# A change to a kernel

A Trainium2 kernel in raw Bass. Each change is traced through the code before it is run; then its result is given, and at the end why.

## The inputs

From the reference program:

~~~python
kernel_name = 'mk_seq_preln_d1_jaxref_r4_ad0c8f'
~~~

The reference program's inputs, by name, type and shape:

~~~text
L0_attn_x: float32 [4, 1024, 512]
L0_attn_W_xproj: float32 [96, 512]
L0_attn_W_dt: float32 [512, 64]
L0_attn_b_dt: float32 [512]
L0_attn_A_log: float32 [512, 16]
L0_attn_D_param: float32 [512]
L0_ffn_w_fc: float32 [2048, 512]
L0_ffn_w_proj: float32 [512, 2048]
~~~

## The kernel

This version passes the check below. Parts that the changes do not touch are left out, as marked.

~~~python
from contextlib import ExitStack
import concourse.bass as bass
from concourse import mybir
ALU = mybir.AluOpType
ACT = mybir.ActivationFunctionType
AX = mybir.AxisListType
F32 = mybir.dt.float32
F16 = mybir.dt.float16
P = 128
LN_EPS = 1e-5
BIT_EPS = 1e-6
QB = 128.0
def build(nc, x, wx_t, wdt_t, b_dt, a_log, d_param, w_pieces, out):
    B, L, D = x.shape
    NS = a_log.shape[2]
    R = wdt_t.shape[0]
    WP, _, F = w_pieces.shape
    ND = D // P
    CH = 512
    NT = CH // P
    HALVES = L // CH
    STEPS = NS * ND
    FC = F // P
    NB = F // 512
    TILES = B * L // P
    XRING = 4
    CG = 4
    BEHIND = 3
    LAG = 3
    DVE_U, DVE_SOFT, DVE_W = 5, 42, 20
    POOL_RSTD, POOL_DU = 4, 50
    PE_U, PE_DC, PE_B, PE_Z, PE_DU = [8, 10, 12, 14], 18, 20, [24, 26, 28, 30], [55, 57, 59, 61]
    ACT_SOFT = 36
    xc = x.rearrange("b l d -> (b l) d").rearrange("(c a p) d -> p c a d", p=P, a=NT)
    oc = out.rearrange("b l d -> (b l) d").rearrange("(i p) d -> p i d", p=P)
    x1_dram = nc.dram_tensor("x1_dram", (B * L, D), F32).ap()
    x1c = x1_dram.rearrange("(c a p) d -> p c a d", p=P, a=NT)
    x1i = x1_dram.rearrange("(i p) d -> p i d", p=P)
    c_dram = nc.dram_tensor("c_dram", (B * HALVES, NS, CH), F32).ap()
    with ExitStack() as ctx:
        def sb(name, shape, dt=F32):
            return ctx.enter_context(nc.sbuf_tensor(name, shape, dt))
        def ps(name, shape, dt=F32):
            return ctx.enter_context(nc.psum_tensor(name, shape, dt))
        def sem(name):
            return ctx.enter_context(nc.semaphore(name))
        ident = sb("ident", [P, P])
        ones = sb("ones", [P, P])
        diag_d = sb("diag_d", [P, ND, P])
        wx = sb("wx", [P, ND, R + 2 * NS])
        wdt = sb("wdt", [R, D])
        bdt = sb("bdt", [P, ND])
        dpar = sb("dpar", [P, ND])
        neg_a = sb("neg_a", [P, ND, NS])
        w = sb("w", [P, WP, F], F16)
        wsum = sb("wsum", [P, WP])
        gam = sb("gam", [P, 2])
        thr = sb("thr", [P, WP])
        nthr = sb("nthr", [P, WP])
        mhalf = sb("mhalf", [P, 4])
        ln_eps = sb("ln_eps", [P, 4])
        bit_eps = sb("bit_eps", [P, 1])
        inv_f = sb("inv_f", [P, 1])
        gsum = sb("gsum", [P, 2])
        spare = sb("spare", [P, 1])
        xa = sb("xa", [P, NT, D])
        xb = sb("xb", [P, NT, D])
        s1 = sb("s1", [P, NT * D])
        raw = sb("raw", [P, F])
        ut = sb("ut", [P, ND, CH])
        delta = sb("delta", [P, 2, ND, CH])
        dut = sb("dut", [P, 2, NT, D])
        s2 = [dut[:, k].rearrange("p a d -> p (a d)") for k in range(2)]
        dc = sb("dc", [R + NS, CH])
        bt = sb("bt", [P, 2, NT, NS])
        bs = sb("bs", [P, 2, NT, D])
        da = sb("da", [P, 4, CH])
        hh = sb("hh", [P, 4, CH])
        pp = sb("pp", [P, 4, CH])
        hst = sb("hst", [P, STEPS])
        st6 = sb("st6", [P, NT, 6])
        mv = sb("mv", [P, NT, 2])
        rs = sb("rs", [P, NT])
        cb = sb("cb", [P, CG, NS // CG * CH])
        y = ps("y", [P, NT, 512])
        dbu = ps("dbu", [P, 2, 512])
        aux = ps("aux", [P, 2, 512])
        w_in = sem("w_in")
        xa_in = sem("xa_in")
        xb_in = sem("xb_in")
        sum_in = [sem(f"sum_in{k}") for k in range(WP)]
        raw_in = sem("raw_in")
        const_ready = sem("const_ready")
        id_ready = sem("id_ready")
        prep = sem("prep")
        abs_done = [sem(f"abs_done{k}") for k in range(2)]
        gam_psum = sem("gam_psum")
        gam_ready = sem("gam_ready")
        below_done = sem("below_done")
        tern_done = sem("tern_done")
        mv_ready = sem("mv_ready")
        bn_ready = sem("bn_ready")
        ve_ready = sem("ve_ready")
        rs_ready = sem("rs_ready")
        u_ready = sem("u_ready")
        aux_full = sem("aux_full")
        aux_free = sem("aux_free")
        c_stored = sem("c_stored")
        cb_in = [sem(f"cb_in{k}") for k in range(CG)]
        absz_ready = sem("absz_ready")
        e_ready = sem("e_ready")
        l_ready = sem("l_ready")
        dchain = sem("dchain")
        du_ready = sem("du_ready")
        skip_done = sem("skip_done")
        bs_ready = sem("bs_ready")
        btr_done = sem("btr_done")
        exp_ready = sem("exp_ready")
        scan_done = sem("scan_done")
        prod_done = sem("prod_done")
        rtr_done = sem("rtr_done")
        x1_added = sem("x1_added")
        x1_out = sem("x1_out")
        state_saved = sem("state_saved")
        AUXN = 14
        BTR0, SCAN0, PROD0, RTR0, AUX0 = 8, 4, 4, 4, 2
        def chunk(b, h):
            return b * HALVES + h
        def carry_wait(value):
            if not isinstance(value, int):
                nc.vector.tensor_copy(spare[:, :], ones[:, 0:1])
        def batches(eng, batch):
            with eng.Fori(0, B - 1) as b:
                batch(b, True)
            batch(B - 1, False)
        with nc.Block() as block:
            @block.sync
            def _(sp):
                sp.dma_start(xa[:, :, :], xc[:, 0]).then_inc(xa_in, 16)
                sp.dma_start(wx[:, :, :], wx_t.rearrange("(a p) e -> p a e", p=P)).then_inc(w_in, 16)
                sp.dma_start(wdt[:, :], wdt_t).then_inc(w_in, 16)
                sp.dma_start(bdt[:, :], b_dt).then_inc(w_in, 16)
                sp.dma_start(dpar[:, :], d_param).then_inc(w_in, 16)
                sp.dma_start(neg_a[:, :, :], a_log).then_inc(w_in, 16)
                for k in range(WP):
                    if k >= CG:
                        sp.wait_ge(abs_done[0], k - CG + 1)
                    sp.dma_start(cb[:, k % CG, :], w_pieces[k]).then_inc(sum_in[k], 16)
                sp.dma_start(xb[:, :, :], xc[:, 0]).then_inc(xb_in, 16)
                sp.wait_ge(u_ready, 1)
                sp.dma_start(xa[:, :, :], xc[:, 1]).then_inc(xa_in, 16)
                def store_c(c):
                    sp.wait_ge(aux_free, c * AUXN + (AUX0 + 5))
                    sp.dma_start(c_dram[bass.ds(c, 1)].rearrange("o n t -> (o n) t"), dc[R:R + NS, :]).then_inc(c_stored, 16)
                    sp.wait_ge(c_stored, c * 16 + 16)
                def spread_c(c, g):
                    rows = c_dram[bass.ds(c, 1), g * (NS // CG):(g + 1) * (NS // CG), :]
                    sp.dma_start(cb[:, g, :], rows.rearrange("o n t -> (o n t)").partition_broadcast(P)).then_inc(cb_in[g], 16)
                store_c(0)
                sp.wait_ge(abs_done[1], WP - CG)
                for g in range(CG):
                    spread_c(0, g)
                def batch(b, more):
                    for h in range(HALVES):
                        c = chunk(b, h)
                        nxt = h + 1 < HALVES or more
                        sp.wait_ge(tern_done, c * NT + NT)
                        sp.dma_start(raw[:, :], w_pieces[bass.ds(c, 1)].rearrange("o p f -> (o p) f")).then_inc(raw_in, 16)
                        if more:
                            sp.wait_ge(u_ready, c + 2)
                            sp.dma_start(xa[:, :, :], xc[:, bass.ds(c + 2, 1)]).then_inc(xa_in, 16)
                        if nxt:
                            store_c(c + 1)
                            for g in range(CG):
                                sp.wait_ge(prod_done, c * STEPS + (PROD0 + (g + 1) * STEPS // CG))
                                spread_c(c + 1, g)
                        sp.wait_ge(x1_added, c + 2)
                        sp.dma_start(x1c[:, bass.ds(c, 1)], xb[:, :, :]).then_inc(x1_out, 16)
                        if nxt:
                            sp.wait_ge(x1_out, c * 16 + 16)
                            sp.dma_start(xb[:, :, :], xc[:, bass.ds(c + 1, 1)]).then_inc(xb_in, 16)
                batches(sp, batch)
                sp.wait_ge(x1_out, 16 * B * HALVES)
            @block.gpsimd
            def _(pool):
                nc.gpsimd.memset(ident[:, :], 0.0).then_inc(id_ready, 1)
                nc.gpsimd.memset(ones[:, :], 1.0).then_inc(id_ready, 1)
                nc.gpsimd.memset(mhalf[:, :], -0.5).then_inc(const_ready, 1)
                nc.gpsimd.memset(ln_eps[:, :], LN_EPS).then_inc(const_ready, 1)
                nc.gpsimd.memset(bit_eps[:, :], BIT_EPS).then_inc(const_ready, 1)
                nc.gpsimd.memset(inv_f[:, :], 1.0 / F).then_inc(const_ready, 1)
                pool.wait_ge(id_ready, 2)
                nc.gpsimd.affine_select(out=ident[:, :], in_=ident[:, :], compare_op=ALU.not_equal, fill=1.0,
                                        base=0, pattern=[[-1, P]], channel_multiplier=1).then_inc(id_ready, 1)
                pool.wait_ge(const_ready, 4)
                def rstd(c):
                    pool.wait_ge(mv_ready, c + 1)
                    nc.gpsimd.tensor_tensor(rs[:, :], mv[:, :, 1], ln_eps[:, :], ALU.add).then_inc(ve_ready, 1)
                    pool.wait_ge(ve_ready, c + 1)
                    nc.gpsimd.tensor_tensor(rs[:, :], rs[:, :], mhalf[:, :], ALU.pow).then_inc(rs_ready, 1)
                def du(c, h, a):
                    pool.wait_ge(dchain, c * 16 + (13 + a))
                    nc.gpsimd.tensor_tensor(s1[:, a * CH:(a + 1) * CH], delta[:, h, a], ut[:, a], ALU.mult).then_inc(du_ready, 1)
                rstd(0)
                for a in range(ND):
                    du(0, 0, a)
                pool.sem_inc(prod_done, PROD0)
                def batch(b, more):
                    for h in range(HALVES):
                        c = chunk(b, h)
                        nxt = h + 1 < HALVES or more
                        for s in range(STEPS):
                            if nxt and s == POOL_RSTD:
                                rstd(c + 1)
                            if nxt and POOL_DU <= s < POOL_DU + ND:
                                du(c + 1, 1 - h, s - POOL_DU)
                            n = s // ND
                            per = NS // CG
                            if s % (ND * per) == 0:
                                pool.wait_ge(cb_in[n // per], c * 16 + 16)
                            pool.wait_ge(scan_done, c * STEPS + (SCAN0 + s + 1))
                            pool.wait_ge(rtr_done, c * STEPS + (s + 1))
                            nc.gpsimd.tensor_tensor(pp[:, s % 4], hh[:, s % 4], cb[:, n // per, n % per * CH:(n % per + 1) * CH],
                                                    ALU.mult).then_inc(prod_done, 1)
                batches(pool, batch)
            @block.scalar
            def _(act):
                def magnitudes(k):
                    act.wait_ge(sum_in[k], 16)
                    nc.scalar.activation(w[:, k], cb[:, k % CG, :], ACT.Abs, accum_out=wsum[:, k:k + 1]).then_inc(abs_done[1], 1)
                def evac_ut(c, a):
                    act.wait_ge(skip_done, c + 1)
                    act.wait_ge(aux_full, c * AUXN + (a + 1))
                    nc.scalar.activation(ut[:, a], aux[:, a % 2], ACT.Copy).then_inc(aux_free, 1)
                def evac_dc(c):
                    act.wait_ge(aux_full, c * AUXN + 5)
                    if not isinstance(c, int) or c > 0:
                        act.wait_ge(c_stored, c * 16)
                    nc.scalar.activation(dc[:, :], aux[0:R + NS, 0], ACT.Copy).then_inc(aux_free, 1)
                def evac_bt(c, h):
                    act.wait_ge(aux_full, c * AUXN + 6)
                    nc.scalar.activation(bt[:, h], aux[:, 1, 0:NT * NS].rearrange("p (a n) -> p a n", a=NT),
                                         ACT.Copy).then_inc(aux_free, 1)
                def evac_z(c, h, a):
                    act.wait_ge(aux_full, c * AUXN + (7 + a))
                    nc.scalar.activation(delta[:, h, a], aux[:, a % 2], ACT.Identity, bias=bdt[:, a:a + 1]).then_inc(aux_free, 1)
                def softplus_parts(c, h):
                    act.wait_ge(aux_free, c * AUXN + (AUX0 + 10))
                    nc.scalar.activation(s2[h], delta[:, h].rearrange("p a t -> p (a t)"), ACT.Abs).then_inc(absz_ready, 1)
                    act.wait_ge(absz_ready, c + 1)
                    nc.scalar.activation(s1[:, :], s2[h], ACT.Exp, scale=-1.0).then_inc(e_ready, 1)
                    act.wait_ge(e_ready, c + 1)
                    nc.scalar.activation(s2[h], s1[:, :], ACT.Ln, bias=1.0).then_inc(l_ready, 1)
                def evac_dut(c, h, t):
                    act.wait_ge(aux_full, c * AUXN + (11 + t))
                    nc.scalar.activation(dut[:, h, t], aux[:, t % 2], ACT.Copy).then_inc(aux_free, 1)
                act.sem_inc(aux_free, AUX0)
                for a in range(ND):
                    evac_ut(0, a)
                evac_dc(0)
                evac_bt(0, 0)
                for a in range(ND):
                    evac_z(0, 0, a)
                softplus_parts(0, 0)
                act.wait_ge(w_in, 5 * 16)
                nc.scalar.activation(neg_a[:, :, :], neg_a[:, :, :], ACT.Exp).then_inc(prep, 1)
                for k in range(CG, WP):
                    magnitudes(k)
                for t in range(NT):
                    evac_dut(0, 0, t)
                def batch(b, more):
                    for h in range(HALVES):
                        c = chunk(b, h)
                        nxt = h + 1 < HALVES or more
                        act.wait_ge(aux_free, c * AUXN + (AUX0 + AUXN))
                        for s in range(STEPS):
                            n, a = divmod(s, ND)
                            if nxt:
                                k = s - LAG
                                if k in PE_U:
                                    evac_ut(c + 1, PE_U.index(k))
                                if k == PE_DC:
                                    evac_dc(c + 1)
                                if k == PE_B:
                                    evac_bt(c + 1, 1 - h)
                                if k in PE_Z:
                                    evac_z(c + 1, 1 - h, PE_Z.index(k))
                                if s == ACT_SOFT:
                                    softplus_parts(c + 1, 1 - h)
                                if k in PE_DU:
                                    evac_dut(c + 1, 1 - h, PE_DU.index(k))
                            if a == 0:
                                act.wait_ge(btr_done, c * STEPS + (s + BTR0 - 4))
                                for t in range(NT):
                                    i = nc.scalar.activation(bs[:, n % 2, t], dut[:, h, t], ACT.Copy,
                                                             scale=bt[:, h, t, n:n + 1])
                                i.then_inc(bs_ready, 1)
                            act.wait_ge(scan_done, c * STEPS + (s + 1))
                            nc.scalar.activation(da[:, s % 4], delta[:, h, a], ACT.Exp,
                                                 scale=neg_a[:, a, n:n + 1]).then_inc(exp_ready, 1)
                        if nxt:
                            for k in PE_DU:
                                if k + LAG >= STEPS:
                                    evac_dut(c + 1, 1 - h, PE_DU.index(k))
                act.wait_ge(prep, 2)
                batches(act, batch)
            @block.tensor
            def _(pe):
                pe.sem_inc(rtr_done, RTR0)
                pe.sem_inc(btr_done, BTR0)
                pe.sem_inc(skip_done, 1)
                pe.wait_ge(id_ready, 3)
                def make_ut(c, a):
                    pe.wait_ge(u_ready, c + 1)
                    pe.wait_ge(aux_free, c * AUXN + (a + 1))
                    for t in range(NT):
                        i = nc.tensor.transpose(aux[:, a % 2, t * P:(t + 1) * P],
                                                s1[:, t * D + a * P:t * D + (a + 1) * P], ident[:, :])
                    i.then_inc(aux_full, 1)
                def make_dc(c):
                    pe.wait_ge(aux_free, c * AUXN + (AUX0 + 4))
                    for a in range(ND):
                        i = nc.tensor.matmul(aux[0:R + NS, 0], wx[:, a, 0:R + NS], ut[:, a], start=(a == 0), stop=(a == ND - 1))
                    i.then_inc(aux_full, 1)
                def make_bt(c):
                    pe.wait_ge(aux_free, c * AUXN + (AUX0 + 4))
                    for t in range(NT):
                        for a in range(ND):
                            i = nc.tensor.matmul(aux[:, 1, t * NS:(t + 1) * NS], ut[:, a, t * P:(t + 1) * P],
                                                 wx[:, a, R + NS:R + 2 * NS], start=(a == 0), stop=(a == ND - 1))
                    i.then_inc(aux_full, 1)
                def make_z(c, a):
                    pe.wait_ge(aux_free, c * AUXN + (7 + a))
                    nc.tensor.matmul(aux[:, a % 2], wdt[:, a * P:(a + 1) * P], dc[0:R, :],
                                     start=True, stop=True).then_inc(aux_full, 1)
                def make_dut(c, t):
                    pe.wait_ge(du_ready, c * ND + ND)
                    pe.wait_ge(aux_free, c * AUXN + (11 + t))
                    for a in range(ND):
                        i = nc.tensor.transpose(aux[:, t % 2, a * P:(a + 1) * P],
                                                s1[:, a * CH + t * P:a * CH + (t + 1) * P], ident[:, :])
                    i.then_inc(aux_full, 1)
                for a in range(ND):
                    make_ut(0, a)
                pe.wait_ge(w_in, 5 * 16)
                make_dc(0)
                make_bt(0)
                for a in range(ND):
                    make_z(0, a)
                for t in range(NT):
                    make_dut(0, t)
                pe.wait_ge(abs_done[0], CG)
                pe.wait_ge(abs_done[1], WP - CG)
                nc.tensor.matmul(y[:, 0, 0:WP], ones[:, :], wsum[:, :], start=True, stop=True).then_inc(gam_psum, 1)
                pe.wait_ge(prep, 3)
                pe.wait_ge(gam_ready, 1)
                def batch(b, more):
                    for h in range(HALVES):
                        c = chunk(b, h)
                        nxt = h + 1 < HALVES or more
                        def spread_b(s):
                            n, a = divmod(s, ND)
                            pe.wait_ge(bs_ready, c * NS + (n + 1))
                            pe.wait_ge(scan_done, c * STEPS + (SCAN0 + s - 1))
                            for t in range(NT):
                                i = nc.tensor.transpose(dbu[:, s % 2, t * P:(t + 1) * P],
                                                        bs[:, n % 2, t, a * P:(a + 1) * P], ident[:, :])
                            i.then_inc(btr_done, 1)
                        def skip():
                            pe.wait_ge(x1_added, c + 1)
                            for t in range(NT):
                                for a in range(ND):
                                    i = nc.tensor.matmul(y[:, t, a * P:(a + 1) * P], ut[:, a, t * P:(t + 1) * P],
                                                         diag_d[:, a], start=(a == 0), stop=False, skip_group_check=True)
                            i.then_inc(skip_done, 1)
                        def gather(s):
                            n, a = divmod(s, ND)
                            pe.wait_ge(prod_done, c * STEPS + (PROD0 + s + 1))
                            for t in range(NT):
                                i = nc.tensor.matmul(y[:, t, a * P:(a + 1) * P], pp[:, s % 4, t * P:(t + 1) * P],
                                                     ident[:, :], is_transpose=True, start=False,
                                                     stop=(s == STEPS - 1), skip_group_check=True)
                            i.then_inc(rtr_done, 1)
                        for s in range(STEPS):
                            spread_b(s)
                            if s == 2:
                                skip()
                            if s >= BEHIND:
                                gather(s - BEHIND)
                            if nxt:
                                if s in PE_U:
                                    make_ut(c + 1, PE_U.index(s))
                                if s == PE_DC:
                                    make_dc(c + 1)
                                if s == PE_B:
                                    make_bt(c + 1)
                                if s in PE_Z:
                                    make_z(c + 1, PE_Z.index(s))
                                if s in PE_DU:
                                    make_dut(c + 1, PE_DU.index(s))
                        for s in range(STEPS - BEHIND, STEPS):
                            gather(s)
                batches(pe, batch)
            @block.vector
            def _(dve):
                def stats(c, t):
                    if t == 0:
                        dve.wait_ge(xa_in, c * 16 + 16)
                    i = nc.vector.bn_stats(st6[:, t], xa[:, t])
                    if t == NT - 1:
                        i.then_inc(bn_ready, 1)
                def aggregate(c):
                    dve.wait_ge(bn_ready, c + 1)
                    carry_wait(c)
                    for t in range(NT):
                        i = nc.vector.bn_aggr(mv[:, t], st6[:, t])
                    i.then_inc(mv_ready, 1)
                def normalise(c, t):
                    if t == 0:
                        dve.wait_ge(rs_ready, c + 1)
                        if not isinstance(c, int) or c > 0:
                            dve.wait_ge(aux_full, c * AUXN)
                    i = nc.vector.tensor_scalar(s1[:, t * D:(t + 1) * D], xa[:, t], mv[:, t, 0:1], rs[:, t:t + 1],
                                                ALU.subtract, ALU.mult)
                    if t == NT - 1:
                        i.then_inc(u_ready, 1)
                def softplus(c, h, k):
                    op, a = divmod(k, ND)
                    z = delta[:, h, a]
                    e = s1[:, a * CH:(a + 1) * CH]
                    r = s2[h][:, a * CH:(a + 1) * CH]
                    if op == 0:
                        dve.wait_ge(l_ready, c + 1)
                        i = nc.vector.scalar_tensor_tensor(z, z, 0.0, r, ALU.max, ALU.add)
                    else:
                        dve.wait_ge(dchain, c * 16 + (k - ND + 1))
                    if op == 1:
                        i = nc.vector.tensor_scalar(r, e, 1.0, 1.0, ALU.add, ALU.subtract)
                    if op == 2:
                        i = nc.vector.tensor_tensor(r, e, r, ALU.subtract)
                    if op == 3:
                        i = nc.vector.tensor_tensor(z, z, r, ALU.add)
                    i.then_inc(dchain, 1)
                def ternarise(c, k):
                    q, second = divmod(k, 2)
                    if k == 0:
                        dve.wait_ge(raw_in, c * 16 + 16)
                    r = raw[:, q * CH:(q + 1) * CH]
                    o = w[:, bass.ds(c, 1), q * CH:(q + 1) * CH].rearrange("p o f -> p (o f)")
                    if not second:
                        nc.vector.tensor_scalar(o, r, nthr[:, bass.ds(c, 1)], None, ALU.is_lt).then_inc(below_done, 1)
                    else:
                        dve.wait_ge(below_done, c * NT + (q + 1))
                        nc.vector.scalar_tensor_tensor(o, r, thr[:, bass.ds(c, 1)], o, ALU.is_gt,
                                                       ALU.subtract).then_inc(tern_done, 1)
                for t in range(NT):
                    stats(0, t)
                aggregate(0)
                for t in range(NT):
                    normalise(0, t)
                for k in range(CG):
                    dve.wait_ge(sum_in[k], 16)
                    nc.vector.tensor_reduce(wsum[:, k:k + 1], cb[:, k], AX.X, ALU.add,
                                            apply_absolute_value=True).then_inc(abs_done[0], 1)
                for k in range(16):
                    softplus(0, 0, k)
                dve.wait_ge(prep, 1)
                nc.vector.tensor_scalar(neg_a[:, :, :], neg_a[:, :, :], -1.0, None, ALU.mult).then_inc(prep, 1)
                for a in range(ND):
                    i = nc.vector.tensor_scalar(diag_d[:, a], ident[:, :], dpar[:, a:a + 1], None, ALU.mult)
                i.then_inc(prep, 1)
                dve.wait_ge(gam_psum, 1)
                nc.vector.tensor_reduce(gsum[:, :], y[:, 0, 0:WP].rearrange("p (k q) -> p k q", k=2), AX.X,
                                        ALU.add).then_inc(gam_ready, 1)
                dve.wait_ge(gam_ready, 1)
                nc.vector.tensor_scalar(gam[:, :], gsum[:, :], 1.0 / (D * F), None, ALU.mult).then_inc(gam_ready, 1)
                dve.wait_ge(gam_ready, 2)
                for k in range(WP):
                    i = nc.vector.tensor_scalar(thr[:, k:k + 1], gam[:, k // CG:k // CG + 1], BIT_EPS, 0.5, ALU.add, ALU.mult)
                i.then_inc(gam_ready, 1)
                dve.wait_ge(gam_ready, 3)
                nc.vector.tensor_scalar(nthr[:, :], thr[:, :], -1.0, None, ALU.mult).then_inc(gam_ready, 1)
                dve.wait_ge(gam_ready, 4)
                dve.sem_inc(scan_done, SCAN0)
                dve.sem_inc(x1_added, 1)
                dve.sem_inc(tern_done, NT)
                def batch(b, more):
                    for h in range(HALVES):
                        c = chunk(b, h)
                        nxt = h + 1 < HALVES or more
                        def add_x(cc):
                            dve.wait_ge(xb_in, cc * 16 + 16)
                            dve.wait_ge(rtr_done, cc * STEPS + (RTR0 + STEPS))
                            for t in range(NT):
                                i = nc.vector.tensor_tensor(xb[:, t], y[:, t], xb[:, t], ALU.add)
                            i.then_inc(x1_added, 1)
                        if h > 0:
                            dve.wait_ge(state_saved, b * NS + NS)
                        for s in range(STEPS):
                            n, a = divmod(s, ND)
                            if h > 0 and s == 2:
                                add_x(c - 1)
                            if nxt:
                                if s < 2:
                                    stats(c + 1, 2 * s)
                                    stats(c + 1, 2 * s + 1)
                                if s == 3:
                                    aggregate(c + 1)
                                if DVE_U <= s < DVE_U + 2:
                                    normalise(c + 1, 2 * (s - DVE_U))
                                    normalise(c + 1, 2 * (s - DVE_U) + 1)
                                if DVE_SOFT <= s < DVE_SOFT + 8:
                                    softplus(c + 1, 1 - h, 2 * (s - DVE_SOFT))
                                    softplus(c + 1, 1 - h, 2 * (s - DVE_SOFT) + 1)
                            if DVE_W <= s < DVE_W + 8:
                                ternarise(c, s - DVE_W)
                            if h == 0 and a == 0 and n > 0:
                                dve.wait_ge(state_saved, b * NS + n)
                            dve.wait_ge(exp_ready, c * STEPS + (s + 1))
                            dve.wait_ge(btr_done, c * STEPS + (BTR0 + s + 1))
                            dve.wait_ge(prod_done, c * STEPS + (s + 1))
                            nc.vector.tensor_tensor_scan(hh[:, s % 4], da[:, s % 4], dbu[:, s % 2],
                                                         hst[:, s:s + 1] if h > 0 else 0.0,
                                                         ALU.mult, ALU.add).then_inc(scan_done, 1)
                            if h + 1 < HALVES and a == ND - 1:
                                dve.wait_ge(scan_done, c * STEPS + (SCAN0 + s + 1))
                                nc.vector.tensor_copy(hst[:, n * ND:(n + 1) * ND], hh[:, :, CH - 1]).then_inc(state_saved, 1)
                    add_x(chunk(b, HALVES - 1))
                batches(dve, batch)
# ... lines 530 to 532 left out
        lo = cf[:, 3 * F:4 * F].bitcast(F16).rearrange("p (r f) -> p r f", r=2)
        xt = xb
        xaf = xa[:, :, :].rearrange("p a d -> p (a d)")
        xq = xaf[:, 0:2 * D].rearrange("p (r d) -> p r d", r=2)
# ... lines 537 to 543 left out
        tb = dbu
        ob = aux
        xt_in = [sem(f"xt_in{k}") for k in range(XRING)]
        out_done = sem("out_done")
# ... lines 548 to 565 left out
        HT = FC // 4
        TPT = 1 + HT
        G = 4
        AHEAD = 3
        RES0 = 2
        XMEAN, XVAR, XA, XK, XMAX = range(5)
        HSUM, HNEG, HSQ, HA, HK, HMAX = 5, 9, 10, 11, 12, 13
        RX, QX, SX, RH, SH = 14, 15, 16, 17, 18
        def missed(i):
            return max(0, i - (TILES - AHEAD)) if isinstance(i, int) else 0
        def t_of_x(i):
            return i if isinstance(i, int) and i < AHEAD else (i - AHEAD) * TPT + (AHEAD + HT)
        def t_of_h(i, k):
            return i * TPT + (AHEAD + k - missed(i))
        def bank_of_h(i, j, k):
            return (j * TPT + AHEAD + k - missed(i)) % 2
        def bank_of_x(i, j):
            return (j * TPT + AHEAD + HT) % 2
        with nc.Block() as block:
            def groups(eng, slot):
                with eng.Fori(0, TILES // G - 1) as g:
                    for j in range(G):
                        slot(g * G + j, j, G)
                for j in range(G):
                    slot(TILES - G + j, j, G - 1 - j)
            @block.sync
            def _(sp):
                for i in range(XRING):
                    sp.dma_start(xt[:, i:i + 1], x1i[:, i:i + 1]).then_inc(xt_in[i], 16)
                def slot(i, j, left):
                    sp.wait_ge(res_done, i + (RES0 + 1))
                    sp.dma_start(oc[:, bass.ds(i, 1)], xt[:, j:j + 1]).then_inc(out_done, 16)
                    if not isinstance(i, int):
                        sp.wait_ge(out_done, i * 16 + 16)
                        sp.dma_start(xt[:, j:j + 1], x1i[:, bass.ds(i + XRING, 1)]).then_inc(xt_in[j], 16)
                groups(sp, slot)
                sp.wait_ge(out_done, 16 * TILES)
            @block.gpsimd
            def _(pool):
                count = [0]
                def link(ins, base):
                    count[0] += 1
                    ins.then_inc(pchain, 1)
                    pool.wait_ge(pchain, base + count[0])
                def scale_x(i, j, base, n):
                    count[0] = n
                    var, r, q = (tiny[:, j, k:k + 1] for k in (XVAR, RX, QX))
                    pool.wait_ge(xmax_ready, i + 1)
                    link(nc.gpsimd.tensor_tensor(r, var, ln_eps[:, 0:1], ALU.add), base)
                    link(nc.gpsimd.tensor_tensor(r, r, mhalf[:, 0:1], ALU.pow), base)
                    link(nc.gpsimd.tensor_tensor(q, r, r, ALU.mult), base)
                    link(nc.gpsimd.tensor_tensor(q, q, var, ALU.mult), base)
                    link(nc.gpsimd.tensor_tensor(q, q, bit_eps[:, :], ALU.add), base)
                    link(nc.gpsimd.tensor_tensor(q, q, mhalf[:, 0:1], ALU.pow), base)
                    link(nc.gpsimd.tensor_tensor(r, r, q, ALU.mult), base)
# ... lines 621 to 623 left out
                def scale_h(i, j, base, n):
                    count[0] = n
                    r = tiny[:, j, RH:RH + 1]
                    pool.wait_ge(hmax_ready, i + 1)
                    pool.wait_ge(squared, i + 1)
                    link(nc.gpsimd.tensor_tensor(r, tiny[:, j, HSQ:HSQ + 1], inv_f[:, :], ALU.mult), base)
                    link(nc.gpsimd.tensor_tensor(r, r, bit_eps[:, :], ALU.add), base)
                    link(nc.gpsimd.tensor_tensor(r, r, mhalf[:, 0:1], ALU.pow), base)
                    link(nc.gpsimd.tensor_tensor(r, r, tiny[:, j, HA:HA + 1], ALU.mult), base)
                    nc.gpsimd.tensor_tensor(tiny[:, j, SH:SH + 1], r, gam[:, 1:2], ALU.mult).then_inc(sh_ready, 1)
                    return count[0]
# ... lines 635 to 638 left out
                def slot(i, j, left):
                    base = i * 12 + (n0 - 8 * missed(i))
                    n = 0
                    if left > 0:
                        n = scale_h(i + 1, (j + 1) % G, base, n)
                    if left >= AHEAD:
                        scale_x(i + AHEAD, (j + AHEAD) % G, base, n)
                groups(pool, slot)
            @block.scalar
            def _(act):
                def gelu(i, j, k):
                    if k == 0:
                        act.wait_ge(sx_ready, i + 1)
                    act.wait_ge(z_full, i * NB + (k + 1))
                    nc.scalar.activation(hb[:, j % 2, k * 512:(k + 1) * 512], y[:, k], ACT.Gelu, scale=tiny[:, j, SX:SX + 1],
                                         accum_out=tiny[:, j, HSUM + k:HSUM + k + 1]).then_inc(gelu_done, 1)
                def centre(i, j):
                    t = tiny[:, j]
                    act.wait_ge(gelu_done, i * NB + NB)
                    nc.scalar.activation(t[:, 19:19 + NB], t[:, HSUM:HSUM + NB], ACT.Copy, scale=-1.0 / F,
                                         accum_out=t[:, HNEG:HNEG + 1]).then_inc(mean_done, 1)
                    act.wait_ge(mean_done, i + 1)
                    nc.scalar.activation(hb[:, j % 2], hb[:, j % 2], ACT.Identity, bias=t[:, HNEG:HNEG + 1]).then_inc(centred, 1)
                    act.wait_ge(centred, i + 1)
                    if not isinstance(i, int) or i > 0:
                        act.wait_ge(squared, i)
                    nc.scalar.activation(squares[:, :], hb[:, j % 2], ACT.Square, accum_out=t[:, HSQ:HSQ + 1]).then_inc(squared, 1)
                def hi_x(i, j, bank):
                    act.wait_ge(t_full, t_of_x(i) + 1)
                    nc.scalar.activation(xhi[:, j % 2], tb[:, bank], ACT.Copy).then_inc(hi_done, 1)
                def hi_h(i, j, k):
                    act.wait_ge(t_full, t_of_h(i, k) + 1)
                    nc.scalar.activation(hi[:, j % 2, k * 512:(k + 1) * 512], tb[:, bank_of_h(i, j, k)],
                                         ACT.Copy).then_inc(hi_done, 1)
                hi_x(0, 0, 0)
                hi_x(1, 1, 1)
# ... lines 675 to 681 left out
                def slot(i, j, left):
# ... lines 683 to 692 left out
                    if left >= AHEAD:
                        hi_x(i + AHEAD, j + AHEAD, bank_of_x(i, j))
                groups(act, slot)
            @block.tensor
            def _(pe):
                def z(i, j, k):
                    if k == 0:
                        pe.wait_ge(lo_done, t_of_x(i) + 1)
                        pe.wait_ge(hi_done, t_of_x(i) + 1)
                    if not isinstance(i, int) or i > 0:
                        pe.wait_ge(gelu_done, i * NB + (k + 1 - NB))
                    for v, part in enumerate((xhi, xlo)):
                        for a in range(ND):
                            m = nc.tensor.matmul(y[:, k], part[:, j % 2, a * P:(a + 1) * P], w1[:, a, k * 512:(k + 1) * 512],
                                                 start=(v == 0 and a == 0), stop=(v == 1 and a == ND - 1))
                    m.then_inc(z_full, 1)
                def free_bank(t):
                    pe.wait_ge(hi_done, t - 1)
                    pe.wait_ge(lo_done, t - 1)
                def transpose_x(i, j, bank):
                    pe.wait_ge(xq_ready, i + 1)
                    for a in range(ND):
                        m = nc.tensor.transpose(tb[:, bank, a * P:(a + 1) * P], xq[:, j % 2, a * P:(a + 1) * P], ident[:, :])
                    m.then_inc(t_full, 1)
                def transpose_h(i, j, k):
                    free_bank(t_of_h(i, k))
                    for a in range(4):
                        q = k * 4 + a
                        m = nc.tensor.transpose(tb[:, bank_of_h(i, j, k), a * P:(a + 1) * P],
                                                hb[:, j % 2, q * P:(q + 1) * P], ident[:, :])
                    m.then_inc(t_full, 1)
                def project(i, j, k):
                    pe.wait_ge(hi_done, t_of_h(i, k) + 1)
                    pe.wait_ge(lo_done, t_of_h(i, k) + 1)
                    for v, part in enumerate((hi, lo)):
                        for a in range(4):
                            q = k * 4 + a
                            m = nc.tensor.matmul(ob[:, j % 2], part[:, j % 2, q * P:(q + 1) * P], w2[:, q],
                                                 start=(k == 0 and v == 0 and a == 0), stop=(k == HT - 1 and v == 1 and a == 3))
                    if k == HT - 1:
                        m.then_inc(o_full, 1)
# ... lines 734 to 765 left out
            def _(dve):
                count = [0]
                def link(ins, base, aggregate=False):
                    count[0] += 1
                    ins.then_inc(chain, 1)
                    dve.wait_ge(chain, base + count[0])
                    if aggregate:
                        carry_wait(base)
# ... lines 774 to 803 left out
                def low_part(k, bank, hi_part, lo_part):
                    dve.wait_ge(hi_done, k + 1)
                    nc.vector.scalar_tensor_tensor(lo_part, tb[:, bank], -QB, hi_part, ALU.max, ALU.subtract).then_inc(lo_done, 1)
                dve.sem_inc(res_done, RES0)
                n = quantise_x(0, 0, 0, 0, None)
                n = quantise_x(1, 1, 0, n, None)
# ... lines 810 to 814 left out
                def slot(i, j, left):
# ... lines 816 to 826 left out
                    nc.vector.scalar_tensor_tensor(xt[:, j], ob[:, j % 2], tiny[:, j, SH:SH + 1], xt[:, j],
                                                   ALU.mult, ALU.add).then_inc(res_done, 1)
                    if left >= AHEAD:
                        p = (j + AHEAD) % 2
                        low_part(t_of_x(i + AHEAD), bank_of_x(i, j), xhi[:, p], xlo[:, p])
                groups(dve, slot)
def kernel(L0_attn_x, L0_attn_W_xproj, L0_attn_W_dt, L0_attn_b_dt, L0_attn_A_log, L0_attn_D_param,
# ... lines 834 to 854 left out
    args = [nc.dram_tensor(f"in_{k}", a.shape, mybir.dt.from_np(a.dtype), kind="ExternalInput").ap()
            for k, a in arrays.items()]
    out = nc.dram_tensor("out", arrays["x"].shape, F32, kind="ExternalOutput").ap()
# ... lines 858 to 861 left out
~~~

## The check

Each version is built for the chip and then run in the instruction-level simulator with its race detector on. The run must end, and the outputs must be finite and agree with the reference within bounds. A version can fail by a data race, a semaphore race, a deadlock, NaN or inf, wrong values, a read of memory that it has not written, or a refusal by the build. The simulator fills memory that was never written with NaN and refuses most reads of bytes that still belong to an earlier tile.

## Change 1, to the kernel above

~~~diff
--- before.py
+++ after.py
@@ -26,11 +26,11 @@
     XRING = 4
     CG = 4
     BEHIND = 3
-    LAG = 3
-    DVE_U, DVE_SOFT, DVE_W = 5, 42, 20
-    POOL_RSTD, POOL_DU = 4, 50
-    PE_U, PE_DC, PE_B, PE_Z, PE_DU = [8, 10, 12, 14], 18, 20, [24, 26, 28, 30], [55, 57, 59, 61]
-    ACT_SOFT = 36
+    LAG = 6
+    DVE_U, DVE_SOFT, DVE_W = 7, 38, 12
+    POOL_RSTD, POOL_DU = 5, 46
+    PE_U, PE_DC, PE_B, PE_Z, PE_DU = [9, 11, 13, 15], 18, 20, [22, 24, 26, 28], [50, 52, 54, 56]
+    ACT_SOFT = 37
     xc = x.rearrange("b l d -> (b l) d").rearrange("(c a p) d -> p c a d", p=P, a=NT)
     oc = out.rearrange("b l d -> (b l) d").rearrange("(i p) d -> p i d", p=P)
     x1_dram = nc.dram_tensor("x1_dram", (B * L, D), F32).ap()
@@ -174,7 +174,7 @@
                             for g in range(CG):
                                 sp.wait_ge(prod_done, c * STEPS + (PROD0 + (g + 1) * STEPS // CG))
                                 spread_c(c + 1, g)
-                        sp.wait_ge(x1_added, c + 2)
+                        sp.wait_ge(x1_added, c * NT + 2 * NT)
                         sp.dma_start(x1c[:, bass.ds(c, 1)], xb[:, :, :]).then_inc(x1_out, 16)
                         if nxt:
                             sp.wait_ge(x1_out, c * 16 + 16)
@@ -243,14 +243,20 @@
                                          ACT.Copy).then_inc(aux_free, 1)
                 def evac_z(c, h, a):
                     act.wait_ge(aux_full, c * AUXN + (7 + a))
+                    nc.scalar.activation(s2[h][:, a * CH:(a + 1) * CH], aux[:, a % 2], ACT.Abs,
+                                         bias=bdt[:, a:a + 1]).then_inc(absz_ready, 1)
                     nc.scalar.activation(delta[:, h, a], aux[:, a % 2], ACT.Identity, bias=bdt[:, a:a + 1]).then_inc(aux_free, 1)
-                def softplus_parts(c, h):
-                    act.wait_ge(aux_free, c * AUXN + (AUX0 + 10))
-                    nc.scalar.activation(s2[h], delta[:, h].rearrange("p a t -> p (a t)"), ACT.Abs).then_inc(absz_ready, 1)
-                    act.wait_ge(absz_ready, c + 1)
-                    nc.scalar.activation(s1[:, :], s2[h], ACT.Exp, scale=-1.0).then_inc(e_ready, 1)
-                    act.wait_ge(e_ready, c + 1)
+                def exp_z(c, h, a):
+                    act.wait_ge(absz_ready, c * ND + (a + 1))
+                    nc.scalar.activation(s1[:, a * CH:(a + 1) * CH], s2[h][:, a * CH:(a + 1) * CH], ACT.Exp,
+                                         scale=-1.0).then_inc(e_ready, 1)
+                def log_z(c, h):
+                    act.wait_ge(e_ready, c * ND + ND)
                     nc.scalar.activation(s2[h], s1[:, :], ACT.Ln, bias=1.0).then_inc(l_ready, 1)
+                def scale_b(h, n, t):
+                    i = nc.scalar.activation(bs[:, n % 2, t], dut[:, h, t], ACT.Copy, scale=bt[:, h, t, n:n + 1])
+                    if t == NT - 1:
+                        i.then_inc(bs_ready, 1)
                 def evac_dut(c, h, t):
                     act.wait_ge(aux_full, c * AUXN + (11 + t))
                     nc.scalar.activation(dut[:, h, t], aux[:, t % 2], ACT.Copy).then_inc(aux_free, 1)
@@ -261,7 +267,9 @@
                 evac_bt(0, 0)
                 for a in range(ND):
                     evac_z(0, 0, a)
-                softplus_parts(0, 0)
+                for a in range(ND):
+                    exp_z(0, 0, a)
+                log_z(0, 0)
                 act.wait_ge(w_in, 5 * 16)
                 nc.scalar.activation(neg_a[:, :, :], neg_a[:, :, :], ACT.Exp).then_inc(prep, 1)
                 for k in range(CG, WP):
@@ -285,19 +293,23 @@
                                     evac_bt(c + 1, 1 - h)
                                 if k in PE_Z:
                                     evac_z(c + 1, 1 - h, PE_Z.index(k))
+                                if k - 1 in PE_Z:
+                                    exp_z(c + 1, 1 - h, PE_Z.index(k - 1))
                                 if s == ACT_SOFT:
-                                    softplus_parts(c + 1, 1 - h)
+                                    log_z(c + 1, 1 - h)
                                 if k in PE_DU:
                                     evac_dut(c + 1, 1 - h, PE_DU.index(k))
-                            if a == 0:
-                                act.wait_ge(btr_done, c * STEPS + (s + BTR0 - 4))
+                            if s == 0:
+                                act.wait_ge(btr_done, c * STEPS + (BTR0 - 4))
                                 for t in range(NT):
-                                    i = nc.scalar.activation(bs[:, n % 2, t], dut[:, h, t], ACT.Copy,
-                                                             scale=bt[:, h, t, n:n + 1])
-                                i.then_inc(bs_ready, 1)
+                                    scale_b(h, 0, t)
                             act.wait_ge(scan_done, c * STEPS + (s + 1))
                             nc.scalar.activation(da[:, s % 4], delta[:, h, a], ACT.Exp,
                                                  scale=neg_a[:, a, n:n + 1]).then_inc(exp_ready, 1)
+                            if n + 1 < NS:
+                                if a == 0:
+                                    act.wait_ge(btr_done, c * STEPS + (s + BTR0))
+                                scale_b(h, n + 1, a)
                         if nxt:
                             for k in PE_DU:
                                 if k + LAG >= STEPS:
@@ -367,8 +379,8 @@
                                                         bs[:, n % 2, t, a * P:(a + 1) * P], ident[:, :])
                             i.then_inc(btr_done, 1)
                         def skip():
-                            pe.wait_ge(x1_added, c + 1)
                             for t in range(NT):
+                                pe.wait_ge(x1_added, c * NT + (t + 1))
                                 for a in range(ND):
                                     i = nc.tensor.matmul(y[:, t, a * P:(a + 1) * P], ut[:, a, t * P:(t + 1) * P],
                                                          diag_d[:, a], start=(a == 0), stop=False, skip_group_check=True)
@@ -482,7 +494,7 @@
                 nc.vector.tensor_scalar(nthr[:, :], thr[:, :], -1.0, None, ALU.mult).then_inc(gam_ready, 1)
                 dve.wait_ge(gam_ready, 4)
                 dve.sem_inc(scan_done, SCAN0)
-                dve.sem_inc(x1_added, 1)
+                dve.sem_inc(x1_added, NT)
                 dve.sem_inc(tern_done, NT)
                 def batch(b, more):
                     for h in range(HALVES):
@@ -492,8 +504,7 @@
                             dve.wait_ge(xb_in, cc * 16 + 16)
                             dve.wait_ge(rtr_done, cc * STEPS + (RTR0 + STEPS))
                             for t in range(NT):
-                                i = nc.vector.tensor_tensor(xb[:, t], y[:, t], xb[:, t], ALU.add)
-                            i.then_inc(x1_added, 1)
+                                nc.vector.tensor_tensor(xb[:, t], y[:, t], xb[:, t], ALU.add).then_inc(x1_added, 1)
                         if h > 0:
                             dve.wait_ge(state_saved, b * NS + NS)
                         for s in range(STEPS):
~~~

### Trace

1. Hunks in order.
- Constants: LAG 3→6, DVE_U 7, DVE_SOFT 38, DVE_W 12, POOL_RSTD 5, POOL_DU 46, PE_U [9,11,13,15], PE_DC 18, PE_B 20, PE_Z [22,24,26,28], PE_DU [50,52,54,56], ACT_SOFT 37.
- sync: the x1 store waits on `x1_added >= c*NT + 2*NT`.
- scalar: `evac_z` gains an Abs from `aux` into `s2[h]`; `softplus_parts` splits into `exp_z` and `log_z`; `scale_b` writes one `bs` quarter.
- scalar prologue and batch: new order for these.
- tensor `skip`: a wait per t.
- vector: seed NT on `x1_added`, and an increment per t.

2. Sizes. STEPS = NS*ND, D = ND*P. `CH=512`, dut `[P,2,NT,D]` and s2 slices `a*CH` need ND*CH = NT*D, which holds; by the input shape D = 512 and ND = 4. NS: PE_DU reached 61 with `k + LAG >= STEPS` handled, so STEPS = 64 and NS = 16 fit. Now 56+6 = 62 < 64, so every evac_dut falls inside the loop and the tail loop does nothing. No evacuation is lost.

3. `x1_added` counts. Seed 4. add_x(cc) brings it to 4+4(cc+1) = 4cc+8. The store of c waits for 4c+8: exact. skip(c), quarter t, waits for 4c+t+1. For c=0, t=0..3 needs 1..4, met by the seed. For c=1, t=0 needs 5, the first add of add_x(0), which read y[:,0]. y is `[P,NT,512]`, one 2 KiB bank per t. Quarter t writes bank t after its add has read it; the adds in flight touch other banks. Increments all come from DVE in order. Closed by `c * NT + (t + 1)`.

4. Does skip precede the first gather? skip runs at s==2 and gather(0) at s==3 on the same queue, unchanged. DVE's add_x(c-1) comes at s==2 before scan 2 for h>0, or at the end of the batch. It needs rtr_done c*64+66 from gather(63), which PE issues at the end of c-1. No new dependency arises.

5. PE waits against ACT, with LAG 6. The aux ring: ACT performs evac_ut(a) at s = 15,17,19,21; evac_dc at 24; bt at 26; z at 28,30,32,34; dut at 56,58,60,62. PE: ut at 9,11,13,15. make_ut(2) at s=13 waits `aux_free >= c*14+3`. The seed is 2, so it needs evac_ut(0), which ACT does at s=15. Can ACT reach s=15 while PE sits at s=13 after gather(10)? Let c=0 and the chunk's waits be read with BTR0=8, SCAN0=4.
ACT at step s waits scan_done ≥ s+1, which means s-3 scans, i.e. scans 0..s-4. For ACT to get to the evac at 15 it must finish s=14: scans through 10. Scan 10 needs btr_done 8+11, spread_b(10), and prod_done ≥ 11, PROD0=4, so products 0..6. PE has done spread_b(13) and gather(10) before make_ut(2).
But gather(10) waits prod_done ≥ 4+11, product 10, needing scan 10. These are all available. Reaching ACT's s=15 also needs `scale_b` waits: at s=12, n+1=4, btr_done ≥ 12+8 = 20, i.e. spreads 0..11. PE has 0..13. No cycle.

6. General form: PE blocked after gather(p-3) at step p, ACT needing to reach q before an evac. ACT reaches q if scans through q-1-4 = q-5 are done; those need spreads through q-5 ≤ p and products through q-9 with rtr for them. Product s needs rtr_done ≥ s+1 with RTR0=2, gathers 0..s-2. Also ACT's scale_b at the last a==0 step ≤ q-1 needs spreads through that step minus 1: btr_done ≥ s+8 means s spreads, 0..s-1.
So PE at p has spreads through p: fine if the latest a==0 step s' ≤ q-1 has s'-1 ≤ p, and q-5 ≤ p. Needed pairs: make_ut(2) p=13 needs q=15: s'=12, good. make_ut(3) p=15 needs evac_ut(1), q=17: s'=16, needs spreads through 15: PE at p=15 has done spread_b(15) before make_ut. Met. q-5=12, good.

7. make_dc p=18 waits `aux_free >= 14c + 6`: evac_ut(3), q=21. ACT must finish step 20. s'=20 is an a==0 step: scale_b at s=20 waits btr_done ≥ 28, i.e. 20 spreads, spread_b(0..19). PE stands at p=18 with spreads 0..18, btr_done = 8+19 = 27. Does ACT's s=20 wait come before the evac at s=21? Loop order: at s=20 the evacs come first (k=14, not in PE_U), then exp, then `if a == 0: act.wait_ge(btr_done, c * STEPS + (s + BTR0))`. n = 5, n+1 < 16. So ACT blocks at s=20 for 28, then would reach evac_ut(3) at s=21 (k=15).

8. Is the PE's count of 27 right? btr_done is seeded 8 once by `pe.sem_inc(btr_done, BTR0)` and spread_b increments 1 each. After spread_b(s) in chunk c: 64c+8+s+1. At s=18: 64c+27. ACT requires 64c+28. Semaphore `aux_free` for chunk c+1: make_dc(c+1) waits (c+1)*14+AUX0+4. Prior chunk leaves aux_free = 2+14(c+1), so it needs all 4 evac_ut(c+1). evac_ut(3) is at k=15, s=21. So PE at s=18 waits for ACT s=21; ACT at s=20 waits for spread_b(19), which follows make_dc in PE's program. This looks like a cycle.

9. Check the old code for calibration: LAG 3, PE_U last 14 → ACT 17; make_dc at 18. ACT's a==0 wait at s=16 was `s + BTR0 - 4` = 12 spreads. No cycle. New wait at s is for bs buffer (n+1)%2, which last held n-1, whose spreads are 4(n-1)..4n-1, up to s-1: 20 spreads at s=20. So the bound is the true buffer reuse requirement and it equals `s + BTR0` = s+8 → s spreads. Confirmed.

10. Can any other increment release either side? btr_done is raised only in spread_b; aux_free in this phase only by ACT evacuations. PE's order within s is spread_b(s), skip, gather(s-3), then make_*. make_dc(c+1) at s=18 precedes spread_b(19). The helper `nxt` is true for c=0 (h=0, HALVES ≥ 2 as hst is used). Both queues are in order. So the cycle is reached in chunk 0, unless ACT has reached s=21 earlier, which the same wait forbids.

11. Earlier stops? make_ut(0), p=9: u_ready needs DVE normalise at s=7,8, whose rs_ready needs Pool's rstd at s=5, after product 4. DVE reaches s=7 with no such conflict: product 4 needs scan 4 and rtr 5 (gathers 0..2, PE s=5). evac_ut(0) at q=15 and evac_ut(1) at 17 do not block before step 16's spreads through 15. PE at p=16,17,18 issues spreads and gathers 13..15, supported by scans through 15; scan 15 needs exp 15, ACT s=15. Good. ACT gets to s=20: scan_done ≥ 21, scans 0..16, satisfied by spreads ≤ 18. Then it stops.

12. Remaining places. `exp_z` writes `s1` quarters while make_ut reads s1; evac_z at k≥22 follows aux_full for those transposes, so that read is over. `s2[1-h]` is dut[:,1-h]: old chunk's dut, last read by `scale_b` of c-1 on ACT, and ACT's wait on `aux_free` at the start of chunk c covers that read. DVE softplus at 38 waits l_ready, `c + 1`, still one increment per chunk. The prologue has PE in straight order without spreads, so it runs through.

13. Weighing. The certain fault is the cycle between PE at step 18 in make_dc and ACT at step 20 in scale_b's wait, on every schedule, in the first chunk. A race report before it is not seen; x1_added's per-quarter order holds. Forecast: the run stops with engines waiting on each other.

Verdict before the run: it deadlocks (chance of passing: 4 in 100).

### Result

The version deadlocked.

~~~text
DeadlockException: Deadlock detected!
simulate(): machine quiescent with 22 timeline(s) still parked — deadlock:
  Core 0: ACT waits for PE, PE waits for ACT.
  The program has branches, so an instruction said to be still to come may never run.
  Core 0: ACT is stuck at I-1631 (Activation, kernel.py:257): btr_done (Sem140) is 27 and must be >= 28. PE I-2929 (Matmult, kernel.py:378) adds 1 on each pass of its loop, and PE is stuck in that loop at I-3233; 255 more instructions would add to it.
  Core 0: PE is stuck at I-3233 (Matmult, kernel.py:335): aux_free (Sem127) is 19 and must be >= 20. ACT I-1589 (Activation, kernel.py:234) adds 1 on each pass of its loop, and ACT is stuck in that loop at I-1631; 41 more instructions would add to it.
  Core 0: DVE is stuck at I-6799 (EventSemaphore, just before kernel.py:533): btr_done (Sem140) is 27 and must be >= 28. PE I-2929 (Matmult, kernel.py:378) adds 1 on each pass of its loop, and PE is stuck in that loop at I-3233; 255 mo
~~~

## Trying a fix

Steps 7 and 8 hold: ACT I-1631 is `scale_b` at step 20, `btr_done` 27 of 28; PE I-3233 is `make_dc`, `aux_free` 19 of 20. DVE's cut message is downstream. Starting `PE_U` one step earlier puts `evac_ut(3)` at step 20, before that wait, keeping `LAG` and its true reuse bound.

~~~diff
--- before.py
+++ after.py
@@ -30,5 +30,5 @@
     DVE_U, DVE_SOFT, DVE_W = 7, 38, 12
     POOL_RSTD, POOL_DU = 5, 46
-    PE_U, PE_DC, PE_B, PE_Z, PE_DU = [9, 11, 13, 15], 18, 20, [22, 24, 26, 28], [50, 52, 54, 56]
+    PE_U, PE_DC, PE_B, PE_Z, PE_DU = [8, 10, 12, 14], 18, 20, [22, 24, 26, 28], [50, 52, 54, 56]
     ACT_SOFT = 37
     xc = x.rearrange("b l d -> (b l) d").rearrange("(c a p) d -> p c a d", p=P, a=NT)
~~~

`evac_ut` moves to steps 14, 16, 18 and 20, so the last needs no spread beyond 15 while PE stands at 18. `make_ut(0)` at 8 needs only DVE's second `normalise`, before scan 8. For `make_z` at 22, `evac_dc` at 24 precedes that step's `scale_b` wait; the later pairs also clear. Buffer guards and counts stay unchanged. The remaining risk is a race in the split softplus or quarter-wise `scale_b` that the deadlock hid. Chance of passing: 88 in 100.

The patched version passed the check.

The pass confirms that starting `PE_U` at 8 breaks the cycle in the simulator; the patched version was not run on a chip. It cures the fault with no wait added or weakened. It gives up the change's later transposes, so `make_ut(0)` returns to step 8, where `normalise` also ends. Moving `PE_DC` to 19 instead would leave `make_z(0)` at 22 needing `evac_dc` at 25, so `PE_Z` would have to move too.

## Why change 1 failed

The deciding rule comes from the code: each queue runs its waits in order, so an evacuation must not sit behind a wait for work that the other engine issues only after receiving it. Before the change, `LAG = 3` put the last `evac_ut` at step 17, and the reuse wait at a given step asked for four spreads fewer, because it guarded the state of that step and not the next one. The Trainium skill's page on debugging hangs names unsatisfiable semaphore waits as a cause, so a chip would hang too (not run).

The trace in hindsight. Steps 7 to 10 decided it; the message confirms them and the first chunk.

Step 4 is false in "rtr_done c*64+66 from gather(63)" for the add of c-1: the call is `add_x(c - 1)` and `RTR0` is 4, so the wait is (c-1)*64 + 68 = c*64 + 4.

Step 6 is false in "RTR0=2, gathers 0..s-2": with `RTR0` 4, product s needs s - 3 gathers, 0 to s - 4. Step 11 repeats the slip in "gathers 0..2, PE s=5": `rtr_done` 5 needs gather 0 alone, which PE issues at step 3. Both waits are weaker than the trace took them to be, so its conclusions hold.

Step 11 is also false in "supported by scans through 15": `spread_b(18)` waits for 4 + 17 = 21, which is 17 scans, through scan 16. ACT step 16 can supply that, so the conclusion holds.

The failing run settles step 11's doubt about an earlier stop but does not reach the later places in step 12. The patched version runs through them and passes. No step rested on left-out lines.

To carry over. When a change delays one engine's evacuations or prefetches into a ring, list, for each blocking wait of the consumer, the producer's waits that precede the evacuation it needs. Compare the exact ring-reuse count with what the blocked consumer has already issued.
